# Reordered opening steps of a three-layer software pipeline: a new step 1 order, split loads for block 2, and the layer-2 low weight split moved to another engine

A Trainium2 kernel in raw Bass, reviewed for correctness before it was run.

## The reference

~~~python
import numpy as np
import jax
import jax.numpy as jnp
def _softmax(x, axis=-1):
    return jax.nn.softmax(x, axis=axis)
def _gelu(x):
    return jax.nn.gelu(x, approximate=True)
def _silu(x):
    return jax.nn.silu(x)
def _sigmoid(x):
    return jax.nn.sigmoid(x)
def _layernorm(x, axis=-1, eps=1e-05):
    m = jnp.mean(x, axis=axis, keepdims=True)
    v = jnp.var(x, axis=axis, keepdims=True)
    return (x - m) / jnp.sqrt(v + eps)
def _scatter_add(tgt, idx, src, axis=0):
    return tgt.at[idx].add(src)
def _segment_sum(src, seg, n):
    return jax.ops.segment_sum(src, seg, n)
kernel_name = 'mk_rec_standalone_d1_rec_r8_55eb64'
def setup_inputs(seed: int=0):
    np.random.seed(seed)
    _w = jnp.asarray
    def _rec_inputs():
        import jax
        import jax.numpy as jnp
        _rk = jax.random.key(seed)
        r_x = -0.000849101 + 1.0004 * jax.random.normal(jax.random.fold_in(_rk, 1), (512, 39, 16), jnp.float32)
        return r_x
    r_x = _rec_inputs()
    def _L0_rec_setup():
        import jax, jax.numpy as jnp
        import numpy as np
        LAYER_SIZES = [128, 128, 128]
        F0 = 39
        D = 16
        B = 256
        key = jax.random.key(seed)
        ks = jax.random.split(key, 4)
        field_nums = [F0, LAYER_SIZES[0] // 2, LAYER_SIZES[1] // 2]
        x = jax.random.normal(ks[0], (B, F0, D), dtype=jnp.float32)
        W0 = jax.random.normal(ks[1], (F0 * field_nums[0], LAYER_SIZES[0]), dtype=jnp.float32) * 0.05
        W1 = jax.random.normal(ks[2], (F0 * field_nums[1], LAYER_SIZES[1]), dtype=jnp.float32) * 0.05
        W2 = jax.random.normal(ks[3], (F0 * field_nums[2], LAYER_SIZES[2]), dtype=jnp.float32) * 0.05
        b0 = jnp.zeros((LAYER_SIZES[0],), jnp.float32)
        b1 = jnp.zeros((LAYER_SIZES[1],), jnp.float32)
        b2 = jnp.zeros((LAYER_SIZES[2],), jnp.float32)
        return {'x': x, 'W0': W0, 'W1': W1, 'W2': W2, 'b0': b0, 'b1': b1, 'b2': b2}
    _L0_rec_all = _L0_rec_setup()
    _L0_rec_in = {k: v for k, v in _L0_rec_all.items() if k in ('W0', 'W1', 'W2', 'b0', 'b1', 'b2')}
    del _L0_rec_all
    return {'r_x': r_x, 'L0_rec_W0': _L0_rec_in['W0'], 'L0_rec_W1': _L0_rec_in['W1'], 'L0_rec_W2': _L0_rec_in['W2'], 'L0_rec_b0': _L0_rec_in['b0'], 'L0_rec_b1': _L0_rec_in['b1'], 'L0_rec_b2': _L0_rec_in['b2']}
def reference(r_x, L0_rec_W0, L0_rec_W1, L0_rec_W2, L0_rec_b0, L0_rec_b1, L0_rec_b2):
    import jax
    import jax.numpy as jnp
    def _L0_rec_ref(x, W0, W1, W2, b0, b1, b2):
        import jax, jax.numpy as jnp
        import numpy as np
        LAYER_SIZES = [128, 128, 128]
        F0 = 39
        D = 16
        B = 256
        Ws = [W0, W1, W2]
        bs = [b0, b1, b2]
        h = x
        outs = []
        n_layers = len(LAYER_SIZES)
        for i, S in enumerate(LAYER_SIZES):
            Fk = h.shape[1]
            Wr = Ws[i].reshape(F0, Fk, S)
            out = jax.nn.relu(jnp.einsum('bfd,bgd,fgs->bsd', x, h, Wr) + bs[i][None, :, None])
            if i != n_layers - 1:
                h, direct = (out[:, :S // 2], out[:, S // 2:])
            else:
                direct = out
            outs.append(direct)
        result = jnp.concatenate(outs, axis=1)
        return jnp.sum(result, axis=-1)
    y = _L0_rec_ref(r_x, L0_rec_W0, L0_rec_W1, L0_rec_W2, L0_rec_b0, L0_rec_b1, L0_rec_b2)
    return y
_drawn_inputs = setup_inputs
def setup_inputs(seed=0):
    import zlib
    import numpy as np
    out = dict(_drawn_inputs(seed))
    spreads = {'L0_rec_b0': (0.0, 0.308), 'L0_rec_b1': (0.0, 0.481), 'L0_rec_b2': (0.0, 0.486)}
    factors = {}
    for name, (base, spread) in spreads.items():
        noise = np.random.default_rng([zlib.crc32(name.encode()), seed]).standard_normal(out[name].shape)
        drawn = base * np.exp(spread * noise) if base else spread * noise
        out[name] = jnp.asarray(drawn.astype(out[name].dtype))
    for name, factor in factors.items():
        out[name] = (out[name] * factor).astype(out[name].dtype)
    return out
~~~

## The kernel before

This version passed the check below.

~~~python
from contextlib import ExitStack
import concourse.bass as bass
from concourse import mybir
F32 = mybir.dt.float32
F32R = mybir.dt.float32r
ALU = mybir.AluOpType
ACT = mybir.ActivationFunctionType
AX_X = mybir.AxisListType.X
FIELDS = 39
DIM = 16
BATCH = 512
SIZE = 128
HALF = SIZE // 2
COLS = BATCH * DIM
N = 512
BLOCKS = COLS // N
PAIRS = BLOCKS // 2
BB = N // DIM
SHIFTS = FIELDS // 2 + 1
PER = 3
T0 = -(-SHIFTS // PER)
P0 = PER * FIELDS
P0_LAST = (SHIFTS - PER * (T0 - 1)) * FIELDS
T12 = -(-FIELDS // 2)
G = 2
TILES = (T0, T12, T12)
KINDS = ("WPWP", "PWPWPPVPPV", "PPWPVPPWPV")
G12 = len(KINDS[1])
SCHEDULE = "111112100122221001212222"
ORDER_1_0 = ((1, "W"), (3, "W"), (0, "W"), (2, "W"), (6, "W"), (4, "P"), (7, "W"), (5, "P"), (8, "P"), (9, "V"))
SCHEDULE_1 = "000011111211222211212222"
RELU1_AT_1 = 4
SPLIT2_AT_1, LOW2_AT_1 = 6, 7
WHOLE_RING, RAW_RING, HI_RING, LO_RING = 4, 4, 6, 4
V_LAG = 2
WARM = 14
XREP_AT = 5
RELU0_AT = 21
RELU1_AT = 0
RELU2_AT = 3
SUM1_AT = 7
SUM2_AT = 8
assert KINDS[1][-1] == KINDS[2][-1] == "V"
def steps(schedule):
    seen, full = [0, 0, 0], []
    for c in schedule:
        layer = int(c)
        full.append((layer, seen[layer], KINDS[layer][seen[layer]]))
        seen[layer] += 1
    assert seen == [len(k) for k in KINDS]
    return full
STEP = steps(SCHEDULE)
BEGIN = {-1: [(0, g, "W") for g in range(len(KINDS[0]))],
         0: [(0, g, "W") for g in range(len(KINDS[0]))] + [(1, g, k) for g, k in ORDER_1_0],
         1: steps(SCHEDULE_1)}
def order(j):
    if isinstance(j, int):
        return [e for e in BEGIN.get(j, STEP) if 0 <= j + (1, 0, -1)[e[0]] < BLOCKS]
    return STEP
def before(kinds, j, pos):
    here = sum(e[2] in kinds for e in order(j)[:pos])
    if isinstance(j, int):
        return here + sum(e[2] in kinds for i in range(-1, j) for e in order(i))
    return before(kinds, 1, 0) + (j - 1) * sum(e[2] in kinds for e in STEP) + here
def first_of(j, layer):
    return next(g for l, g, _ in order(j) if l == layer)
def tiles_of(layer, g):
    return range(G * g, min(G * g + G, TILES[layer]))
def rows_of(layer, t):
    if layer == 0:
        return P0 if t < T0 - 1 else P0_LAST
    return 128
def weight_places():
    place, n = {}, {"split": 0, "whole": 0}
    for layer, g, kind in sorted(STEP):
        for t in tiles_of(layer, g):
            if kind != "W":
                place[layer, t] = n["split"]
                n["split"] += 1
            elif layer:
                place[layer, t] = n["whole"]
                n["whole"] += 1
            else:
                place[layer, t] = t
    return place, n["split"], n["whole"]
PLACE, N_SPLIT, N_WHOLE = weight_places()
SPLIT_TILES = [[t for l, g, k in sorted(STEP) if l == layer and k != "W" for t in tiles_of(l, g)]
               for layer in range(3)]
SPLIT_FROM = [PLACE[layer, ts[0]] for layer, ts in enumerate(SPLIT_TILES)]
SPLIT_COUNT = [len(ts) for ts in SPLIT_TILES]
SPLIT0 = [(PLACE[0, tiles_of(0, g)[0]], tiles_of(0, g)) for g, k in enumerate(KINDS[0]) if k != "W"]
FOLD = (range(0, G), range(G, T0))
assert sorted(g for g, _ in ORDER_1_0) == list(range(G12))
assert len(SPLIT0) > 0 and SPLIT_COUNT[1] <= 16 and SPLIT_COUNT[2] <= 16
def cin(nc, x, x0, w0a, w0b, w1, w2, w_rest, b, out):
    with ExitStack() as ctx:
        def sb(name, shape, dt=F32):
            return ctx.enter_context(nc.sbuf_tensor(name, shape, dt))
        def psum(name, shape):
            return ctx.enter_context(nc.psum_tensor(name, shape, F32))
        def sem(name):
            return ctx.enter_context(nc.semaphore(name))
        w0 = sb("w0", [128, T0, SIZE])
        w_whole = sb("w_whole", [128, N_WHOLE, SIZE])
        w_hi = sb("w_hi", [128, N_SPLIT, SIZE], F32R)
        w_lo = sb("w_lo", [128, N_SPLIT, SIZE], F32R)
        bias = sb("bias", [128, 3])
        xfirst = sb("xfirst", [128, 1 + T0, N])
        xshift = xfirst[0:P0, 1:1 + T0, :]
        xwide = sb("xwide", [128, 2, T12, N])
        z_whole = sb("z_whole", [128, WHOLE_RING, G, N])
        z_raw = sb("z_raw", [128, RAW_RING, G, N])
        z_hi = sb("z_hi", [128, HI_RING, G, N], F32R)
        z_lo = sb("z_lo", [128, LO_RING, G, N], F32R)
        zeros = sb("zeros", [128, N], F32R)
        direct = sb("direct", [128, 2, N])
        last = sb("last", [128, N])
        sums01 = sb("sums01", [128, BATCH])
        sums2 = sb("sums2", [128, BATCH])
        acc = [psum(f"acc{l}", [128, N]) for l in range(3)]
        h = [psum("h0", [128, N]), psum("h1", [128, N])]
        xrep_psum = psum("xrep_psum", [128, N])
        z_psum = psum("z_psum", [128, G, N])
        stage = [None, xwide[:, 1, T12 - 4:T12, :].rearrange("p a (b s) -> p (a b) s", s=SIZE),
                 xwide[:, 1, T12 - 8:T12 - 4, :].rearrange("p a (b s) -> p (a b) s", s=SIZE)]
        xsecond = xwide[:, 1, 0:1 + T0, :]
        w0_parts = z_raw[:].rearrange("p a g n -> p (a g n)")
        w0_part = [w0_parts[:, 0:2 * G * SIZE].rearrange("p (e t s) -> p e t s", e=2, s=SIZE),
                   w0_parts[:, 2 * G * SIZE:2 * T0 * SIZE].rearrange("p (e t s) -> p e t s", e=2, s=SIZE)]
        w0_in = [sem("w0_in0"), sem("w0_in1")]
        w0_folded = sem("w0_folded")
        w_staged = [None, sem("w1_staged"), sem("w2_staged")]
        w_whole_in = sem("w_whole_in")
        w_hi_made = sem("w_hi_made")
        w_lo_made = sem("w_lo_made")
        w1_lo_made = sem("w1_lo_made")
        w2_lo_made = sem("w2_lo_made")
        bias_in = sem("bias_in")
        xfirst_in = sem("xfirst_in")
        xfirst_head_in = [sem("xfirst_head_in0"), sem("xfirst_head_in1")]
        xsecond_in = [sem("xsecond_in0"), sem("xsecond_in1")]
        xw_in = [[sem(f"xw_in{p}_{g}") for g in range(G12)] for p in range(2)]
        made = {k: sem(f"z_made_{k}") for k in "WPV"}
        hi_made = sem("hi_made")
        lo_made = {"P": sem("lo_made_P"), "V": sem("lo_made_V")}
        whole_used = sem("whole_used")
        split_used = sem("split_used")
        xrep_ready = sem("xrep_ready")
        h_ready = [sem("h0_ready"), sem("h1_ready")]
        acc_read = [sem(f"acc_read{l}") for l in range(3)]
        summed = sem("summed")
        zero_set = sem("zero_set")
        zeros_made = sem("zeros_made")
        out_sent = sem("out_sent")
        def step_of(pair, par):
            return 2 * pair + 1 + par
        def slot(kinds, pair, par, pos, ring):
            j = step_of(pair, par)
            return before(kinds, j if isinstance(j, int) else 3 + par, pos) % ring
        for kinds, ring in (("W", WHOLE_RING), ("P", RAW_RING), ("PV", HI_RING), ("PV", LO_RING)):
            assert 2 * sum(e[2] in kinds for e in STEP) % ring == 0
        def place_of(j, layer):
            return [e[:2] for e in order(j)].index((layer, len(KINDS[layer]) - 1))
        def made_all(j, layer):
            at = place_of(j, layer)
            kind = order(j)[at][2]
            return made[kind], before(kind, j, at) + 1
        def ready(eng, semaphore, value):
            if not isinstance(value, int) or value > 0:
                eng.wait_ge(semaphore, value)
        def take(eng, z, hi, lo, layer, g):
            n = len(tiles_of(layer, g))
            rows = P0 if layer == 0 else 128
            if layer and g == G12 - 1:
                under = slice(HALF, 128)
                eng.tensor_tensor(lo[:, 0:n - 1, :], z[:, 0:n - 1, :], hi[:, 0:n - 1, :].bitcast(F32), ALU.subtract)
                return eng.tensor_tensor(hi[under, n - 1, :], z[under, n - 1, :], hi[under, n - 1, :].bitcast(F32),
                                         ALU.subtract)
            return eng.tensor_tensor(lo[0:rows, 0:n, :], z[0:rows, 0:n, :], hi[0:rows, 0:n, :].bitcast(F32),
                                     ALU.subtract)
        block = ctx.enter_context(nc.Block())
        @block.sync
        def _(sp):
            def load_first(j, landed, slots=range(1 + T0), tile=xfirst):
                src = bass.AP(x0.tensor, x0.offset + 128 * (1 + T0) * N * j + N * slots[0],
                              [[(1 + T0) * N, 128], [1, len(slots) * N]])
                sp.dma_start(tile[:, slots[0]:slots[-1] + 1, :], src).then_inc(landed, 16)
            def load_wide(j, half, g):
                src = bass.AP(x.tensor, x.offset + 128 * T12 * N * j + 128 * G * N * g, [[G * N, 128], [1, G * N]])
                sp.dma_start(xwide[:, half, G * g:G * (g + 1), :], src).then_inc(xw_in[half][g], 16)
            def refill(pair, par):
                j = step_of(pair, par)
                for pos, (layer, g, kind) in enumerate(order(j)):
                    if layer == 0 and g == len(KINDS[0]) - 1 and not (isinstance(j, int) and j + 2 >= BLOCKS):
                        sp.wait_ge(*made_all(j, 0))
                        load_first(j + 2, xfirst_in)
                    if layer == 2 and not (isinstance(j, int) and j + 1 >= BLOCKS):
                        sp.wait_ge(made[kind], before(kind, j, pos) + 1)
                        load_wide(j + 1, par, g)
            load_first(0, xfirst_head_in[0], range(0, 1 + G))
            sp.dma_start(w0_part[0], w0a).then_inc(w0_in[0], 16)
            sp.dma_start(w0_part[1], w0b).then_inc(w0_in[1], 16)
            load_first(0, xfirst_head_in[1], range(1 + G, 1 + 2 * G))
            sp.dma_start(bias[:], b).then_inc(bias_in, 16)
            load_first(0, xfirst_in, range(1 + 2 * G, 1 + T0))
            load_first(1, xsecond_in[0], range(0, 1 + G), xsecond)
            load_first(1, xsecond_in[1], range(1 + G, 1 + T0), xsecond)
            load_wide(0, 0, ORDER_1_0[0][0])
            sp.dma_start(w_whole[:], w_rest).then_inc(w_whole_in, 16)
            load_wide(0, 0, ORDER_1_0[1][0])
            sp.dma_start(stage[1][:, 0:SPLIT_COUNT[1], :], w1).then_inc(w_staged[1], 16)
            for g, _ in ORDER_1_0[2:]:
                load_wide(0, 0, g)
            sp.wait_ge(*made_all(-1, 0))
            load_first(2, xfirst_in)
            sp.wait_ge(*made_all(0, 0))
            for g in range(2):
                load_wide(1, 1, g)
            sp.dma_start(stage[2][:, 0:SPLIT_COUNT[2], :], w2).then_inc(w_staged[2], 16)
            for g in range(2, G12 - 4):
                load_wide(1, 1, g)
            sp.wait_ge(w1_lo_made, 1)
            sp.wait_ge(whole_used, before("W", 1, 0))
            for g in range(G12 - 2, G12):
                load_wide(1, 1, g)
            sp.wait_ge(w2_lo_made, 1)
            for g in range(G12 - 4, G12 - 2):
                load_wide(1, 1, g)
            for par in range(2):
                refill(0, par)
            with sp.Fori(1, PAIRS - 2) as pair:
                for par in range(2):
                    refill(pair, par)
            for par in range(2):
                refill(PAIRS - 2, par)
            done = BATCH - BB
            sp.wait_ge(summed, 2 * BLOCKS - 1)
            sp.dma_start(out[0:HALF, :], sums01[HALF:SIZE, :]).then_inc(out_sent, 16)
            sp.dma_start(out[HALF:SIZE, :], sums01[0:HALF, :]).then_inc(out_sent, 16)
            sp.dma_start(out[SIZE:2 * SIZE, 0:done], sums2[:, 0:done]).then_inc(out_sent, 16)
            sp.wait_ge(summed, 2 * BLOCKS)
            sp.dma_start(out[SIZE:2 * SIZE, done:BATCH], sums2[:, done:BATCH]).then_inc(out_sent, 16)
            sp.wait_ge(out_sent, 64)
        @block.vector
        def _(dve):
            def products(pair, par, pos):
                j = step_of(pair, par)
                layer, g, kind = order(j)[pos]
                n = len(tiles_of(layer, g))
                rows = P0 if layer == 0 else 128
                if layer == 0:
                    if isinstance(j, int) and j == -1:
                        if g < len(xfirst_head_in):
                            dve.wait_ge(xfirst_head_in[g], 16)
                        elif g == len(xfirst_head_in):
                            dve.wait_ge(xfirst_in, 16)
                    elif isinstance(j, int) and j == 0:
                        if g < len(xsecond_in):
                            dve.wait_ge(xsecond_in[g], 16)
                    elif g == 0:
                        dve.wait_ge(xrep_ready, j)
                        dve.wait_ge(xfirst_in, 16 * (j + 1))
                    if isinstance(j, int) and j < 1:
                        tile = xfirst if j < 0 else xsecond
                        in0 = tile[0:P0, 0:1, :].to_broadcast([P0, n, N])
                        in1 = tile[0:P0, 1 + G * g:1 + G * g + n, :]
                    else:
                        in0 = xrep_psum[0:P0, None, :].to_broadcast([P0, n, N])
                        in1 = xshift[:, G * g:G * g + n, :]
                elif layer == 1:
                    if g == first_of(j, 1):
                        dve.wait_ge(h_ready[0], 2 * (j + 1))
                    dve.wait_ge(xw_in[1 - par][g], 16 * (pair + par + 1))
                    in0 = h[0][:, None, :].to_broadcast([128, n, N])
                    in1 = xwide[:, 1 - par, G * g:G * g + n, :]
                else:
                    if g == 0:
                        dve.wait_ge(h_ready[1], 2 * j)
                    in0 = h[1][:, None, :].to_broadcast([128, n, N])
                    in1 = xwide[:, par, G * g:G * g + n, :]
                number = before(kind, j, pos)
                if kind == "W":
                    ready(dve, whole_used, number - WHOLE_RING + 1)
                    dst = z_whole[0:rows, slot("W", pair, par, pos, WHOLE_RING), 0:n, :]
                elif kind == "P":
                    ready(dve, lo_made["P"], number - RAW_RING + 1)
                    dst = z_raw[0:rows, slot("P", pair, par, pos, RAW_RING), 0:n, :]
                else:
                    ready(dve, lo_made["V"], number)
                    dst = z_psum[0:rows, 0:n, :]
                nc.vector.tensor_tensor(dst, in0, in1, ALU.mult).then_inc(made[kind], 1)
            def subtract(pair, par, pos):
                j = step_of(pair, par)
                layer, g, _ = order(j)[pos]
                number = before("PV", j, pos)
                dve.wait_ge(hi_made, number + 1)
                ready(dve, split_used, number - LO_RING + 1)
                take(nc.vector, z_psum,
                     z_hi[:, slot("PV", pair, par, pos, HI_RING)],
                     z_lo[:, slot("PV", pair, par, pos, LO_RING)], layer, g).then_inc(lo_made["V"], 1)
            def sum_direct(j, half):
                dve.wait_ge(acc_read[1], j + 1)
                nc.vector.tensor_reduce(sums01[:, bass.ds(BB * j, BB)],
                                        direct[:, half, :].rearrange("p (b d) -> p b d", d=DIM),
                                        AX_X, ALU.add).then_inc(summed, 1)
            def sum_last(j):
                dve.wait_ge(acc_read[2], j + 1)
                nc.vector.tensor_reduce(sums2[:, bass.ds(BB * j, BB)],
                                        last[:].rearrange("p (b d) -> p b d", d=DIM),
                                        AX_X, ALU.add).then_inc(summed, 1)
            def step(pair, par):
                j = step_of(pair, par)
                late = []
                if (not isinstance(j, int) or j > 1) and order(j - 1)[-1][2] == "V":
                    late.append((V_LAG - 1, pair + par - 1, 1 - par, len(order(j - 1)) - 1))
                for pos, (layer, g, kind) in enumerate(order(j)):
                    while late and (kind == "V" or pos > late[0][0]):
                        subtract(*late.pop(0)[1:])
                    if pos == SUM1_AT and not (isinstance(j, int) and j < 1):
                        sum_direct(j - 1, par)
                    if pos == SUM2_AT and not (isinstance(j, int) and j < 2):
                        sum_last(j - 2)
                    if isinstance(j, int) and j == 1 and pos == LOW2_AT_1:
                        a, n = SPLIT_FROM[2], SPLIT_COUNT[2]
                        dve.wait_ge(w_hi_made, len(SPLIT0) + 2)
                        nc.vector.tensor_tensor(w_lo[:, a:a + n, :], stage[2][:, 0:n, :],
                                                w_hi[:, a:a + n, :].bitcast(F32), ALU.subtract).then_inc(w2_lo_made, 1)
                    products(pair, par, pos)
                    if kind == "V":
                        late.append((pos + V_LAG, pair, par, pos))
                kept = order(j)[-1][2] == "V" and not (isinstance(j, int) and j == 0)
                for p in late[:-1] if kept else late:
                    subtract(*p[1:])
            def fold(k):
                ts = FOLD[k]
                dve.wait_ge(w0_in[k], 16)
                nc.vector.tensor_tensor(w0[:, ts[0]:ts[-1] + 1, :], w0_part[k][:, 0], w0_part[k][:, 1],
                                        ALU.add).then_inc(w0_folded, 1)
            zero = z_whole[:, WHOLE_RING - 1, 0, :]
            nc.vector.memset(zero, 0.0).then_inc(zero_set, 1)
            dve.wait_ge(zero_set, 1)
            nc.vector.tensor_copy(zeros[:], zero).then_inc(zeros_made, 1)
            dve.wait_ge(zeros_made, 1)
            products(-1, 0, 0)
            fold(0)
            fold(1)
            for pos in range(1, len(order(-1))):
                products(-1, 0, pos)
            step(-1, 1)
            for par in range(2):
                step(0, par)
            with dve.Fori(1, PAIRS - 1) as pair:
                for par in range(2):
                    step(pair, par)
            for par in range(2):
                step(PAIRS - 1, par)
            subtract(PAIRS - 1, 1, len(order(BLOCKS)) - 1)
            sum_last(BLOCKS - 1)
        @block.gpsimd
        def _(pool):
            def subtract(pair, par, pos):
                j = step_of(pair, par)
                layer, g, _ = order(j)[pos]
                number = before("PV", j, pos)
                pool.wait_ge(hi_made, number + 1)
                ready(pool, split_used, number - LO_RING + 1)
                take(nc.gpsimd, z_raw[:, slot("P", pair, par, pos, RAW_RING)],
                     z_hi[:, slot("PV", pair, par, pos, HI_RING)],
                     z_lo[:, slot("PV", pair, par, pos, LO_RING)], layer, g).then_inc(lo_made["P"], 1)
            def step(pair, par):
                j = step_of(pair, par)
                for pos, (layer, g, kind) in enumerate(order(j)):
                    if kind == "P":
                        subtract(pair, par, pos)
            def split(raw, a, n, rows, hi_count):
                pool.wait_ge(w_hi_made, hi_count)
                return nc.gpsimd.tensor_tensor(w_lo[0:rows, a:a + n, :], raw, w_hi[0:rows, a:a + n, :].bitcast(F32),
                                               ALU.subtract)
            for i, (a, ts) in enumerate(SPLIT0):
                split(w0[0:P0, ts[0]:ts[-1] + 1, :], a, len(ts), P0, i + 1).then_inc(w_lo_made, 1)
            split(stage[1][:, 0:SPLIT_COUNT[1], :], SPLIT_FROM[1], SPLIT_COUNT[1], 128,
                  len(SPLIT0) + 1).then_inc(w1_lo_made, 1)
            step(-1, 1)
            for par in range(2):
                step(0, par)
            with pool.Fori(1, PAIRS - 1) as pair:
                for par in range(2):
                    step(pair, par)
            for par in range(2):
                step(PAIRS - 1, par)
        @block.tensor
        def _(pe):
            def contract(pair, par, pos):
                j = step_of(pair, par)
                layer, g, kind = order(j)[pos]
                ts = tiles_of(layer, g)
                last_g = g == len(KINDS[layer]) - 1
                first_g = g == first_of(j, layer)
                dst = acc[layer][:, :]
                number = before(kind, j, pos)
                def matmul(w, z, t, first, final):
                    rows = rows_of(layer, t)
                    place = t if w is w0 else PLACE[layer, t] - (SPLIT_FROM[1] if w is stage[1] else 0)
                    return nc.tensor.matmul(dst, w[0:rows, place, :], z[0:rows, t - G * g, :],
                                            start=first and first_g and t == G * g,
                                            stop=final and t == TILES[layer] - 1)
                if first_g:
                    if layer == 2 and isinstance(j, int) and j == 1:
                        pe.wait_ge(w2_lo_made, 1)
                    ready(pe, acc_read[layer], j + (1, 0, -1)[layer])
                if kind == "W":
                    pe.wait_ge(made["W"], number + 1)
                    z = z_whole[:, slot("W", pair, par, pos, WHOLE_RING)]
                    w = w0 if layer == 0 else w_whole
                    if layer == 1 and isinstance(j, int) and j == 0 and g == first_of(j, 1):
                        pe.wait_ge(w_whole_in, 16)
                    if layer and KINDS[layer][g] != "W":
                        pe.wait_ge(w_staged[1], 16)
                        w = stage[1]
                    for t in ts:
                        mm = matmul(w, z, t, True, True)
                    mm.then_inc(whole_used, 1)
                    return
                if isinstance(j, int) and (layer, j) == (0, 1):
                    pe.wait_ge(w_lo_made, len(SPLIT0))
                if isinstance(j, int) and (layer, j) == (1, 0):
                    pe.wait_ge(w1_lo_made, 1)
                pe.wait_ge(hi_made, before("PV", j, pos) + 1)
                hi = z_hi[:, slot("PV", pair, par, pos, HI_RING)]
                stacked = ts[-1] if layer and last_g else None
                ts = [t for t in ts if t != stacked]
                for t in ts:
                    matmul(w_hi, hi, t, True, False)
                for t in ts:
                    matmul(w_lo, hi, t, False, False)
                pe.wait_ge(lo_made[kind], number + 1)
                lo = z_lo[:, slot("PV", pair, par, pos, LO_RING)]
                for t in ts:
                    mm = matmul(w_hi, lo, t, False, stacked is None)
                if stacked is not None:
                    matmul(w_hi, hi, stacked, False, False)
                    mm = matmul(w_lo, hi, stacked, False, True)
                mm.then_inc(split_used, 1)
            def step(pair, par):
                for pos in range(len(order(step_of(pair, par)))):
                    contract(pair, par, pos)
            pe.wait_ge(zeros_made, 1)
            for _ in range(WARM):
                nc.tensor.matmul(acc[2][:, :], zeros[:, 0:SIZE], zeros[:], start=True, stop=True)
            pe.wait_ge(w0_folded, 1)
            contract(-1, 0, 0)
            pe.wait_ge(w0_folded, 2)
            for pos in range(1, len(order(-1))):
                contract(-1, 0, pos)
            step(-1, 1)
            for par in range(2):
                step(0, par)
            with pe.Fori(1, PAIRS - 1) as pair:
                for par in range(2):
                    step(pair, par)
            for par in range(2):
                step(PAIRS - 1, par)
        @block.scalar
        def _(act):
            def high_part(pair, par, pos):
                j = step_of(pair, par)
                layer, g, kind = order(j)[pos]
                n = len(tiles_of(layer, g))
                rows = P0 if layer == 0 else 128
                act.wait_ge(made[kind], before(kind, j, pos) + 1)
                ready(act, split_used, before("PV", j, pos) - HI_RING + 1)
                if kind == "P":
                    src = z_raw[0:rows, slot("P", pair, par, pos, RAW_RING), 0:n, :]
                else:
                    src = z_psum[0:rows, 0:n, :]
                nc.scalar.copy(z_hi[0:rows, slot("PV", pair, par, pos, HI_RING), 0:n, :], src).then_inc(hi_made, 1)
            def relu(dst, src, layer, rows):
                return nc.scalar.activation(dst, src, ACT.Relu, bias=bias[rows, layer:layer + 1])
            def wait_acc(layer, j):
                at = place_of(j, layer)
                if order(j)[at][2] == "W":
                    act.wait_ge(whole_used, before("W", j, at) + 1)
                else:
                    act.wait_ge(split_used, before("PV", j, at) + 1)
            def copy_xrep(j):
                act.wait_ge(xfirst_in, 16 * (j + 1))
                if not isinstance(j, int) or j > 1:
                    act.wait_ge(*made_all(j - 1, 0))
                nc.scalar.copy(xrep_psum[0:P0, :], xfirst[0:P0, 0, :]).then_inc(xrep_ready, 1)
            def relu0(j, half):
                wait_acc(0, j)
                if not isinstance(j, int) or j >= 0:
                    act.wait_ge(*made_all(j, 1))
                a = acc[0]
                relu(h[0][0:HALF, :], a[0:HALF, :], 0, slice(0, HALF)).then_inc(h_ready[0], 1)
                relu(h[0][HALF:, :], a[0:HALF, :], 0, slice(0, HALF)).then_inc(h_ready[0], 1)
                relu(direct[HALF:, half, :], a[HALF:, :], 0, slice(HALF, SIZE)).then_inc(acc_read[0], 1)
            def relu1(j, half):
                wait_acc(1, j - 1)
                if not isinstance(j, int) or j > 1:
                    act.wait_ge(*made_all(j - 1, 2))
                a = acc[1]
                relu(h[1][0:HALF, :], a[HALF:, :], 1, slice(HALF, SIZE)).then_inc(h_ready[1], 1)
                relu(h[1][HALF:, :], a[HALF:, :], 1, slice(HALF, SIZE)).then_inc(h_ready[1], 1)
                relu(direct[0:HALF, half, :], a[0:HALF, :], 1, slice(0, HALF)).then_inc(acc_read[1], 1)
            def relu2(j):
                wait_acc(2, j - 1)
                relu(last[:], acc[2][:, :], 2, slice(0, SIZE)).then_inc(acc_read[2], 1)
            def step(pair, par):
                j = step_of(pair, par)
                def has(low, high):
                    return not isinstance(j, int) or low <= j <= high
                for pos, (layer, g, kind) in enumerate(order(j)):
                    if pos == XREP_AT and has(2, BLOCKS - 2):
                        copy_xrep(j)
                    if pos == RELU0_AT and has(1, BLOCKS - 2):
                        relu0(j, par)
                    if pos == (RELU1_AT_1 if isinstance(j, int) and j == 1 else RELU1_AT) and has(1, BLOCKS):
                        relu1(j, par)
                    if pos == RELU2_AT and has(2, BLOCKS):
                        relu2(j)
                    if isinstance(j, int) and j == 1 and pos == SPLIT2_AT_1:
                        split_layer(2)
                    if kind != "W":
                        high_part(pair, par, pos)
                if isinstance(j, int) and j == 0:
                    copy_xrep(1)
                    relu0(j, par)
            def split(raw, a, n, rows):
                nc.scalar.copy(w_hi[0:rows, a:a + n, :], raw).then_inc(w_hi_made, 1)
            def split_layer(layer):
                act.wait_ge(w_staged[layer], 16)
                split(stage[layer][:, 0:SPLIT_COUNT[layer], :], SPLIT_FROM[layer], SPLIT_COUNT[layer], 128)
            act.wait_ge(w0_folded, 2)
            for a, ts in SPLIT0:
                split(w0[0:P0, ts[0]:ts[-1] + 1, :], a, len(ts), P0)
            act.wait_ge(bias_in, 16)
            relu0(-1, 0)
            split_layer(1)
            step(-1, 1)
            for par in range(2):
                step(0, par)
            with act.Fori(1, PAIRS - 1) as pair:
                for par in range(2):
                    step(pair, par)
            for par in range(2):
                step(PAIRS - 1, par)
            relu2(BLOCKS + 1)
def kernel(r_x, L0_rec_W0, L0_rec_W1, L0_rec_W2, L0_rec_b0, L0_rec_b1, L0_rec_b2):
    import numpy as np
    import concourse.bacc as bacc
    from concourse.bass_utils import run_bass_kernel_spmd
    x = np.asarray(r_x).transpose(1, 0, 2).reshape(FIELDS, BLOCKS, N).transpose(1, 0, 2)
    w0 = np.asarray(L0_rec_W0).reshape(FIELDS, FIELDS, SIZE)
    w0a = np.zeros((128, T0, SIZE), np.float32)
    w0b = np.zeros((128, T0, SIZE), np.float32)
    f = np.arange(FIELDS)
    for s in range(SHIFTS):
        g = (f + s) % FIELDS
        rows = FIELDS * (s // T0) + f
        w0a[rows, s % T0] = w0[f, g]
        if s:
            w0b[rows, s % T0] = w0[g, f]
    pairs = [(t, T12 + t if t < T12 - 1 else t) for t in range(T12)]
    def tiled(w):
        w = w.reshape(FIELDS, HALF, SIZE)
        return w[pairs].reshape(T12, 128, SIZE).transpose(1, 0, 2)
    def some(w, layer, whole):
        return w[:, [t for g, k in enumerate(KINDS[layer]) if (k == "W") == whole for t in tiles_of(layer, g)]]
    def swapped(w):
        return np.concatenate([w[..., HALF:], w[..., :HALF]], axis=-1)
    w1 = tiled(swapped(np.asarray(L0_rec_W1)))
    w2 = tiled(np.asarray(L0_rec_W2))
    x0 = np.zeros((BLOCKS, 128, 1 + T0, N), np.float32)
    for a in range(PER):
        x0[:, FIELDS * a:FIELDS * (a + 1), 0] = x
        for t in range(T0):
            x0[:, FIELDS * a:FIELDS * (a + 1), 1 + t] = x[:, (f + T0 * a + t) % FIELDS]
    arrays = {
        "x": np.repeat(x[:, pairs].reshape(BLOCKS, G12, G, 2, N).transpose(0, 1, 3, 2, 4), HALF, axis=2),
        "x0": x0,
        "w0a": np.stack([w0a[:, :G], w0b[:, :G]], axis=1),
        "w0b": np.stack([w0a[:, G:], w0b[:, G:]], axis=1),
        "w1": some(w1, 1, False),
        "w2": some(w2, 2, False),
        "w_rest": np.concatenate([some(w1, 1, True), some(w2, 2, True)], axis=1),
        "b": np.stack([np.asarray(L0_rec_b0), swapped(np.asarray(L0_rec_b1)), np.asarray(L0_rec_b2)], axis=1),
    }
    arrays = {k: np.ascontiguousarray(v) for k, v in arrays.items()}
    nc = bacc.Bacc("TRN2", target_bir_lowering=False, num_devices=1,
                   dynamic_dma_scratch_size=1024)
    args = [nc.dram_tensor(k, v.shape, F32, kind="ExternalInput").ap() for k, v in arrays.items()]
    out = nc.dram_tensor("out", (2 * SIZE, BATCH), F32, kind="ExternalOutput").ap()
    cin(nc, *args, out)
    r = run_bass_kernel_spmd(nc, [arrays], core_ids=[0])
    return np.ascontiguousarray(r.results[0]["out"].T)
~~~

## The change

The change shortens the pipeline's ramp-up. Step 1 gets its own explicit order: all four layer-0 groups run as whole fp32 products, and two whole layer-2 groups come early, so the tensor engine has work before the layer-2 weights are split. Block 2's first-layer data arrives in three pieces with their own waits, and the layer-2 weights are fetched earlier. The low part of those weights is now computed on GpSimd instead of the vector engine, and the running product counts for the loop are based on step 3, because step 1 no longer matches the steady schedule.

~~~diff
--- before.py
+++ after.py
@@ -26,12 +26,12 @@
 TILES = (T0, T12, T12)
 KINDS = ("WPWP", "PWPWPPVPPV", "PPWPVPPWPV")
 G12 = len(KINDS[1])
 SCHEDULE = "111112100122221001212222"
-ORDER_1_0 = ((1, "W"), (3, "W"), (0, "W"), (2, "W"), (6, "W"), (4, "P"), (7, "W"), (5, "P"), (8, "P"), (9, "V"))
-SCHEDULE_1 = "000011111211222211212222"
-RELU1_AT_1 = 4
-SPLIT2_AT_1, LOW2_AT_1 = 6, 7
+ORDER_0 = "00W 01W 02W 03W 11W 13W 10W 12W 16W 14P 17W 15P 18P 19V"
+ORDER_1 = ("00W 01W 22W 27W 02W 03W 20P 10P 11W 21P 12P 23P 13W 14P 24V 15P 16V 25P 17P 18P 19V "
+           "26P 28P 29V")
+SPLIT2_AT_1 = 2
 WHOLE_RING, RAW_RING, HI_RING, LO_RING = 4, 4, 6, 4
 V_LAG = 2
 WARM = 14
 XREP_AT = 5
@@ -50,19 +50,19 @@
     assert seen == [len(k) for k in KINDS]
     return full
 STEP = steps(SCHEDULE)
 BEGIN = {-1: [(0, g, "W") for g in range(len(KINDS[0]))],
-         0: [(0, g, "W") for g in range(len(KINDS[0]))] + [(1, g, k) for g, k in ORDER_1_0],
-         1: steps(SCHEDULE_1)}
+         0: [(int(e[0]), int(e[1]), e[2]) for e in ORDER_0.split()],
+         1: [(int(e[0]), int(e[1]), e[2]) for e in ORDER_1.split()]}
 def order(j):
     if isinstance(j, int):
         return [e for e in BEGIN.get(j, STEP) if 0 <= j + (1, 0, -1)[e[0]] < BLOCKS]
     return STEP
 def before(kinds, j, pos):
     here = sum(e[2] in kinds for e in order(j)[:pos])
     if isinstance(j, int):
         return here + sum(e[2] in kinds for i in range(-1, j) for e in order(i))
-    return before(kinds, 1, 0) + (j - 1) * sum(e[2] in kinds for e in STEP) + here
+    return before(kinds, 3, 0) + (j - 3) * sum(e[2] in kinds for e in STEP) + here
 def first_of(j, layer):
     return next(g for l, g, _ in order(j) if l == layer)
 def tiles_of(layer, g):
     return range(G * g, min(G * g + G, TILES[layer]))
@@ -89,9 +89,10 @@
 SPLIT_FROM = [PLACE[layer, ts[0]] for layer, ts in enumerate(SPLIT_TILES)]
 SPLIT_COUNT = [len(ts) for ts in SPLIT_TILES]
 SPLIT0 = [(PLACE[0, tiles_of(0, g)[0]], tiles_of(0, g)) for g, k in enumerate(KINDS[0]) if k != "W"]
 FOLD = (range(0, G), range(G, T0))
-assert sorted(g for g, _ in ORDER_1_0) == list(range(G12))
+assert sorted(e[:2] for e in BEGIN[1]) == sorted(e[:2] for e in STEP)
+assert sorted(e[:2] for e in BEGIN[0]) == sorted(e[:2] for e in STEP if e[0] < 2)
 assert len(SPLIT0) > 0 and SPLIT_COUNT[1] <= 16 and SPLIT_COUNT[2] <= 16
 def cin(nc, x, x0, w0a, w0b, w1, w2, w_rest, b, out):
     with ExitStack() as ctx:
         def sb(name, shape, dt=F32):
@@ -204,21 +205,22 @@
             sp.dma_start(bias[:], b).then_inc(bias_in, 16)
             load_first(0, xfirst_in, range(1 + 2 * G, 1 + T0))
             load_first(1, xsecond_in[0], range(0, 1 + G), xsecond)
             load_first(1, xsecond_in[1], range(1 + G, 1 + T0), xsecond)
-            load_wide(0, 0, ORDER_1_0[0][0])
+            wide = [g for layer, g, _ in order(0) if layer == 1]
+            load_wide(0, 0, wide[0])
             sp.dma_start(w_whole[:], w_rest).then_inc(w_whole_in, 16)
-            load_wide(0, 0, ORDER_1_0[1][0])
+            load_wide(0, 0, wide[1])
             sp.dma_start(stage[1][:, 0:SPLIT_COUNT[1], :], w1).then_inc(w_staged[1], 16)
-            for g, _ in ORDER_1_0[2:]:
+            for g in wide[2:]:
                 load_wide(0, 0, g)
             sp.wait_ge(*made_all(-1, 0))
-            load_first(2, xfirst_in)
+            load_first(2, xfirst_head_in[0], range(0, 1 + G))
+            load_first(2, xfirst_head_in[1], range(1 + G, 1 + 2 * G))
+            sp.dma_start(stage[2][:, 0:SPLIT_COUNT[2], :], w2).then_inc(w_staged[2], 16)
+            load_first(2, xfirst_in, range(1 + 2 * G, 1 + T0))
             sp.wait_ge(*made_all(0, 0))
-            for g in range(2):
-                load_wide(1, 1, g)
-            sp.dma_start(stage[2][:, 0:SPLIT_COUNT[2], :], w2).then_inc(w_staged[2], 16)
-            for g in range(2, G12 - 4):
+            for g in range(G12 - 4):
                 load_wide(1, 1, g)
             sp.wait_ge(w1_lo_made, 1)
             sp.wait_ge(whole_used, before("W", 1, 0))
             for g in range(G12 - 2, G12):
@@ -256,8 +258,15 @@
                             dve.wait_ge(xfirst_in, 16)
                     elif isinstance(j, int) and j == 0:
                         if g < len(xsecond_in):
                             dve.wait_ge(xsecond_in[g], 16)
+                    elif isinstance(j, int) and j == 1:
+                        if g == 0:
+                            dve.wait_ge(xrep_ready, 1)
+                        if g < len(xfirst_head_in):
+                            dve.wait_ge(xfirst_head_in[g], 32)
+                        elif g == len(xfirst_head_in):
+                            dve.wait_ge(xfirst_in, 32)
                     elif g == 0:
                         dve.wait_ge(xrep_ready, j)
                         dve.wait_ge(xfirst_in, 16 * (j + 1))
                     if isinstance(j, int) and j < 1:
@@ -273,9 +282,9 @@
                     dve.wait_ge(xw_in[1 - par][g], 16 * (pair + par + 1))
                     in0 = h[0][:, None, :].to_broadcast([128, n, N])
                     in1 = xwide[:, 1 - par, G * g:G * g + n, :]
                 else:
-                    if g == 0:
+                    if g == first_of(j, 2):
                         dve.wait_ge(h_ready[1], 2 * j)
                     in0 = h[1][:, None, :].to_broadcast([128, n, N])
                     in1 = xwide[:, par, G * g:G * g + n, :]
                 number = before(kind, j, pos)
@@ -319,13 +328,8 @@
                     if pos == SUM1_AT and not (isinstance(j, int) and j < 1):
                         sum_direct(j - 1, par)
                     if pos == SUM2_AT and not (isinstance(j, int) and j < 2):
                         sum_last(j - 2)
-                    if isinstance(j, int) and j == 1 and pos == LOW2_AT_1:
-                        a, n = SPLIT_FROM[2], SPLIT_COUNT[2]
-                        dve.wait_ge(w_hi_made, len(SPLIT0) + 2)
-                        nc.vector.tensor_tensor(w_lo[:, a:a + n, :], stage[2][:, 0:n, :],
-                                                w_hi[:, a:a + n, :].bitcast(F32), ALU.subtract).then_inc(w2_lo_made, 1)
                     products(pair, par, pos)
                     if kind == "V":
                         late.append((pos + V_LAG, pair, par, pos))
                 kept = order(j)[-1][2] == "V" and not (isinstance(j, int) and j == 0)
@@ -369,8 +373,11 @@
                      z_lo[:, slot("PV", pair, par, pos, LO_RING)], layer, g).then_inc(lo_made["P"], 1)
             def step(pair, par):
                 j = step_of(pair, par)
                 for pos, (layer, g, kind) in enumerate(order(j)):
+                    if isinstance(j, int) and j == 1 and pos == SPLIT2_AT_1:
+                        split(stage[2][:, 0:SPLIT_COUNT[2], :], SPLIT_FROM[2], SPLIT_COUNT[2], 128,
+                              len(SPLIT0) + 2).then_inc(w2_lo_made, 1)
                     if kind == "P":
                         subtract(pair, par, pos)
             def split(raw, a, n, rows, hi_count):
                 pool.wait_ge(w_hi_made, hi_count)
@@ -404,10 +411,8 @@
                     return nc.tensor.matmul(dst, w[0:rows, place, :], z[0:rows, t - G * g, :],
                                             start=first and first_g and t == G * g,
                                             stop=final and t == TILES[layer] - 1)
                 if first_g:
-                    if layer == 2 and isinstance(j, int) and j == 1:
-                        pe.wait_ge(w2_lo_made, 1)
                     ready(pe, acc_read[layer], j + (1, 0, -1)[layer])
                 if kind == "W":
                     pe.wait_ge(made["W"], number + 1)
                     z = z_whole[:, slot("W", pair, par, pos, WHOLE_RING)]
@@ -420,12 +425,14 @@
                     for t in ts:
                         mm = matmul(w, z, t, True, True)
                     mm.then_inc(whole_used, 1)
                     return
-                if isinstance(j, int) and (layer, j) == (0, 1):
+                if isinstance(j, int) and (layer, j) == (0, 2):
                     pe.wait_ge(w_lo_made, len(SPLIT0))
                 if isinstance(j, int) and (layer, j) == (1, 0):
                     pe.wait_ge(w1_lo_made, 1)
+                if isinstance(j, int) and (layer, j) == (2, 1):
+                    pe.wait_ge(w2_lo_made, 1)
                 pe.wait_ge(hi_made, before("PV", j, pos) + 1)
                 hi = z_hi[:, slot("PV", pair, par, pos, HI_RING)]
                 stacked = ts[-1] if layer and last_g else None
                 ts = [t for t in ts if t != stacked]
@@ -482,9 +489,12 @@
                     act.wait_ge(whole_used, before("W", j, at) + 1)
                 else:
                     act.wait_ge(split_used, before("PV", j, at) + 1)
             def copy_xrep(j):
-                act.wait_ge(xfirst_in, 16 * (j + 1))
+                if isinstance(j, int) and j == 1:
+                    act.wait_ge(xfirst_head_in[0], 32)
+                else:
+                    act.wait_ge(xfirst_in, 16 * (j + 1))
                 if not isinstance(j, int) or j > 1:
                     act.wait_ge(*made_all(j - 1, 0))
                 nc.scalar.copy(xrep_psum[0:P0, :], xfirst[0:P0, 0, :]).then_inc(xrep_ready, 1)
             def relu0(j, half):
@@ -514,19 +524,19 @@
                     if pos == XREP_AT and has(2, BLOCKS - 2):
                         copy_xrep(j)
                     if pos == RELU0_AT and has(1, BLOCKS - 2):
                         relu0(j, par)
-                    if pos == (RELU1_AT_1 if isinstance(j, int) and j == 1 else RELU1_AT) and has(1, BLOCKS):
+                    if pos == RELU1_AT and has(1, BLOCKS):
                         relu1(j, par)
                     if pos == RELU2_AT and has(2, BLOCKS):
                         relu2(j)
                     if isinstance(j, int) and j == 1 and pos == SPLIT2_AT_1:
                         split_layer(2)
                     if kind != "W":
                         high_part(pair, par, pos)
                 if isinstance(j, int) and j == 0:
+                    relu0(j, par)
                     copy_xrep(1)
-                    relu0(j, par)
             def split(raw, a, n, rows):
                 nc.scalar.copy(w_hi[0:rows, a:a + n, :], raw).then_inc(w_hi_made, 1)
             def split_layer(layer):
                 act.wait_ge(w_staged[layer], 16)
~~~

## The check

The check is the build for the chip, then a run in the instruction-level simulator with its race detector on. The run must end, and the outputs must be finite and agree with the reference within bounds. The ways it can end:

A. it passes
B. a data race: two accesses to the same memory (SBUF, PSUM or DRAM) that nothing orders, a PSUM bank conflict among them
C. a semaphore race: a wait that different increments can meet, or an increment or clear that is not ordered with a wait and can change what the wait sees
D. deadlock or hang: instructions wait on each other for ever, whether the build finds the cycle, the simulator stops, or the run times out
E. NaN or inf turns up in an output or on the way
F. wrong values: finite, but they differ from the reference by more than the check allows
G. a read of memory that was never written or still holds another tile's data, or an access out of bounds
H. the build refuses the kernel: no space, an operand or instruction that the hardware rules do not allow, or a check of the builder such as low-precision accumulation
I. the chip stops the program with an error

## The review, before the run

**Counts.** `ORDER_1` holds 8 W, 12 P and 4 V, against 6, 14 and 4 in `STEP`. Entering step 1, W=14, P=3, V=1, PV=4. Step 2 starts at 22, 15, 5, 20, and step 3 at 28, 29, 9, 38. Integer steps sum the real orders. Symbolic steps use `before(kinds, 3, 0) + (j - 3) * ...`, correct because steps 2 and up are `STEP`. `slot` uses `3 + par`, and two steps advance 12, 28 and 36, all divisible by their rings.

**Least trusted place.** In the first loop trip, `made_all(j - 1, 0)` and the carried `subtract` evaluate `before` at j=2. The factor `(j - 3)` is then -1, where the old base kept it positive. For P this is 29 - 14 = 15 plus `here`, the right value. Only a refusal of negative intermediates could hurt.

**xfirst.** Block 2 loads slots 0–2, 3–4 and 5–7 after `made_all(-1, 0)`, so block 0's readers are done. The head semaphores go 16 to 32, and `xfirst_in` goes 16, 32, then 48 for block 3. The step 1 waits of 32 at g=0, 1, 2 cover slots 1–2, 3–4 and 5–7. Each earlier 16 was consumed before the next load started, so no wait is ambiguous. `copy_xrep(1)` reads slot 0 after `xfirst_head_in[0]` reaches 32. Block 3's load waits for `made_all(1, 0)`, which follows `xrep_ready`.

**stage[2].** It is half 1, tiles 12–15. `xsecond` is tiles 0–7 and `stage[1]` is 16–19, so the earlier DMA overwrites nothing. ACT copies it to `w_hi`, the fourth `w_hi_made`; GpSimd waits for `len(SPLIT0) + 2` = 4. SP waits for `w2_lo_made` before groups 6 and 7 overwrite it. PE waits for `w2_lo_made` before its first split layer-2 group, 20P. Groups 22W and 27W read only `w_whole`, whose arrival PE awaited in step 0.

**Layer 0 in step 1.** All W, so `w0` is indexed by `t`, and the first split use moves to step 2, where `w_lo_made` is awaited. `relu0(1)` takes the W branch of `wait_acc`: `whole_used` ≥ 20, group 03W.

**Layer 2 start.** `first_of(1, 2)` is 2, so the start flag lands on tile 4. DVE now tests `g == first_of(j, 2)` for `h_ready[1]` ≥ 2. Group 29V still closes the layer, so `made_all` and the stop flag hold.

**PSUM reuse.** `relu0(1)` rewrites `h0` after `made["V"]` ≥ 4, 19V being the last layer-1 product. `relu1(2)` rewrites `h1` after V ≥ 5. `copy_xrep(2)` waits for W ≥ 20. `acc[0]` in step 1 waits for `acc_read[0]` ≥ 2. `z_psum` is safe: 16V forces the subtraction of 24V first, 18P forces that of 16V, and 29V forces that of 19V. 29V's own subtraction carries into step 2.

**direct.** `sum_direct(0)` at position 7 precedes 19V, whose product gates `relu0(1)`'s overwrite of half 0.

**Deadlock.** `relu1(1)` at position 0 needs `split_used` ≥ 4, and step 0 drains its last V itself. That releases `h_ready[1]`, then ACT's layer-2 split, GpSimd's split, and PE's 20P. DVE's 24V subtraction needs `split_used` ≥ 7 (21P), 16V's needs 9 (23P), and 19V's needs 13 (16V). 28P needs `lo_made["P"]` ≥ 11, and that GpSimd work needs only `split_used` ≥ 10. ACT's 29V needs 14 (25P). Each points backwards in the order. SP's wait for `w2_lo_made` precedes the group 6 load that 16V needs, and the GpSimd split depends on neither.

**Build and numerics.** Removed names have no remaining uses, both new asserts hold, and `split` is defined before the GpSimd `step` runs. Shapes and dtypes match existing forms. Step 1 layer 0 becomes more precise.

Chances: A 88%, B 3%, C 1%, D 3%, E 0.5%, F 2%, G 0.5%, H 1.5%, I 0.5%.

Forecast: A

## The result

The version passed the check.

## An earlier try

An earlier version of this change deadlocked:

~~~text
DeadlockException: Deadlock detected!
simulate(): machine quiescent with 11 timeline(s) still parked — deadlock:
  core 0 I-1179: parked on SemWait { wait: SyncWait { sync_type: semaphore, id: 139, ant_name: Some("hi_made"), wait_mode: sem_ge_reg, wait_value: None, wait_reg: Some("Pool_tmp_1175") }, receive_overhead_ns: 8 }
  core 0 I-1817: parked on DeviceAcquire { device: Engine { engine: PE, component: WAIT_STAGE }, role: OTHER, parts: DeviceParts { mask: 65535, mode: 0 } }
  core 0 I-1817: parked on SemWait { wait: SyncWait { sync_type: semaphore, id: 141, ant_name: Some("lo_made_V"), wait_mode: sem_ge_imm, wait_value: Some(9), wait_reg: None }, receive_overhead_ns: 29 }
  core 0 I-1818: parked on DeviceAcquire { device: Engine { engine: PE, component: WAIT_STAGE }, role: OTHER, parts: DeviceParts { mask: 65535, mode: 0 } }
  core 0 I-1819: parked on DeviceAcquire { device: Engine { engine: PE, component: WAIT_STAGE }, role: OTHER, parts: DeviceParts { mask: 65535, mode: 0 } }
  core 0 I-1821: parked on DeviceAcquire { device: Engine { engine: PE, component: WAIT_STAGE }, role: OTHER, parts: DeviceParts { mask: 65535, mode: 0 } }
[cut]
~~~

From that version to this one:

~~~diff
--- before.py
+++ after.py
@@ -61,7 +61,7 @@
     here = sum(e[2] in kinds for e in order(j)[:pos])
     if isinstance(j, int):
         return here + sum(e[2] in kinds for i in range(-1, j) for e in order(i))
-    return before(kinds, 1, 0) + (j - 1) * sum(e[2] in kinds for e in STEP) + here
+    return before(kinds, 3, 0) + (j - 3) * sum(e[2] in kinds for e in STEP) + here
 def first_of(j, layer):
     return next(g for l, g, _ in order(j) if l == layer)
 def tiles_of(layer, g):
~~~

## Which parts matter

Each of these was run through the same check:

- the change without its part at lines 260 to 277 (from `elif g == 0:`) of the kernel before: failed with a data race ("PsumBankConflict: PSUM bank conflict (core 0): DVE READ(h1) and the earlier Activation WRITE(h1) both use PSUM bank 4, partitions 0-31, and nothing orders them: the earlier instruction is Activation instruction #15 and engine DVE is only synchronized with Activation instructions through #14. Two engines may not access one 2048-byte PSUM bank within the same 32-partition quadrant at the same time, reads included and whether or not their bytes overlap (here partitions 0-63 on Activation and 0-127 on DVE): the bank is one single-ported RAM per partition and")

## Why

**The base of the product counts.** An earlier try decides this one. It differs from the passing version by a single line: it kept `before(kinds, 1, 0) + (j - 1) * sum(...)` and deadlocked.

`STEP` holds 6 W, 14 P and 4 V, while `ORDER_1` holds 8, 12 and 4. Entering step 3 the true counts are W 28, P 29, V 9, PV 38. The old base gives 26, 31, 9 and 40. `slot` was not affected, because it counts with the integer `3 + par`; only the waits were wrong.

In code order, PE's last work in step 2 is 29V, the ninth V, so it waits for `lo_made_V` at the immediate 9. That is the value in the trace. DVE subtracts that V in the first loop trip, after the products 10P and 11W and before 12P. Under the old base this subtraction waits for `hi_made` ≥ 40; the true number is 38.

On ACT, the 38th high part is step 2's 29V. The next is 10P of step 3, which under the old base waits for `made["P"]` ≥ 32. DVE's 10P brings that count only to 30. So DVE waits for ACT, ACT waits for DVE's later P products, and PE waits for DVE. Pool's parked wait on `hi_made` through a register fits its loop subtraction, which asks for two too many. The DVE and ACT lines are cut from the trace, so their parts are counted from the code.

The new line starts from `before(kinds, 3, 0)`. At j=2 the factor is -1, which is right because step 2 is a `STEP`.

**The first reader of h1 in step 1.** `ORDER_1` puts 22W and 27W at positions 2 and 3, and 20P at position 6. The passing code waits at `if g == first_of(j, 2):`, so the wait stands before 22W. With that part left out, `g == 0` puts the wait at 20P, after two products have read `h[1]`. The run then reported "DVE READ(h1) and the earlier Activation WRITE(h1)".

The numbers in that message fit. ACT's engine instructions, counted from one without waits, are two splits, three of `relu0(-1)`, the layer-1 split, four high parts, three of `relu0(0)` and `copy_xrep(1)`, which is #14. The first `relu1(1)` write, to partitions 0-63, is #15. DVE reached #14 through `xrep_ready`.

**Block 2's pieces.** Slots 0–2, 3–4 and 5–7 signal `xfirst_head_in[0]`, `xfirst_head_in[1]` and `xfirst_in`. The DVE waits for 32 at g = 0, 1 and 2 match those pieces. The left-out part removed the DVE waits on the two heads too, but the run stopped on `h1`. A missing wait on the second head is therefore not run by itself.

**Layer-2 weights.** `stage[2]` is tiles 12–15 of half 1, clear of `xsecond` (0–7) and `stage[1]` (16–19). Pool waits for `w_hi_made` ≥ 4. PE waits for `w2_lo_made` at 20P, its first split layer-2 group; SP waits for it before loading groups 6 and 7. 22W and 27W take their weights from `w_whole`, awaited in step 0. Leaving out any of these waits is not run.

**What stays open.** The swap of `relu0(j, par)` and `copy_xrep(1)`, the move of the low split to GpSimd and the earlier `w2` load were not removed separately. The pass shows that they work together, not that each is needed.

## On a chip

The PSUM page of the Trainium skill says that two engines meeting in one bank and quadrant raise an error on the chip instead of being arbitrated, so the `h1` ordering matters there as well; the pass shows it only in the simulator. Nothing shown covers a run on a chip, so its timing, any gain from the new order and the rounding of the float32r parts there remain open.

## The review in hindsight

The forecast was right, and the deciding step was the count table: "Step 2 starts at 22, 15, 5, 20, and step 3 at 28, 29, 9, 38", followed by the remark that symbolic steps are "correct because steps 2 and up are `STEP`". The earlier try shows that this line separates a deadlock from a pass.

The place named as least trusted was the same line, but for a lesser reason: the negative factor at j=2. The review did not work out what the old base would have given (26, 31, 9, 40), which would have shown why the line had to change.

The line "DVE now tests `g == first_of(j, 2)` for `h_ready[1]` ≥ 2" found the other decisive condition. It did not say that 22W and 27W would otherwise read `h[1]` before the wait, and the run with that part left out reports such an unordered read of `h1`.

## What to carry to other kernels

When an unrolled opening step gets a different mix of instruction kinds from the loop body, recompute each count per kind at the loop's entry and check the closed formula against it. Here the total of step 1 stayed at 24, yet two P fewer and two W more left the old formula two too high for P and two too low for W, and the kernel deadlocked. When a group order changes, also look for every wait tied to a fixed group number such as `g == 0`, and check which group now needs it first; here, with the `h_ready[1]` wait left at `g == 0`, the run reported a PSUM bank conflict on `h1`.
